# A change to a kernel

A Trainium2 kernel in raw Bass. Each change is traced through the code before it is run; then its result is given, and at the end why.

## The kernel

This version passes the check below. Parts that the changes do not touch are left out, as marked.

~~~python
from contextlib import ExitStack
import concourse.bass as bass
import numpy as np
from concourse import mybir
P = 128
BANK = 512
ALU = mybir.AluOpType
ACT = mybir.ActivationFunctionType
AX = mybir.AxisListType
F32 = mybir.dt.float32
F32R = mybir.dt.float32r
BF16 = mybir.dt.bfloat16
I32 = mybir.dt.int32
# ... lines 14 to 33 left out
):
    B, S, D = x_in.shape
    IT = w1.shape[0]
    INTER = IT * P
    RANK = c2_w.shape[0]
    DH = wo.shape[0]
    E = experts
    R = a_w.shape[2] - E
    SEG = 32
    KD = D // P
# ... lines 44 to 50 stand in the diff
    EPS = 1e-5
    QK_SCALE = float(DH) ** -0.5
    Q = P // 4
    assert D == BANK and S == BANK and DH == P and RANK <= Q and E <= Q and R * 2 == P and IT % 2 == 0
    x_rows = x_in.rearrange("b (t p) d -> b p t d", p=P)
    out_rows = out.rearrange("b (t p) d -> b p t d", p=P)
    mid = nc.dram_tensor("mid_state", (B, S, D), F32, kind="Internal").ap()
    mid_rows = mid.rearrange("b (t p) d -> b p t d", p=P)
    ctx = ExitStack()
    with ctx:
        def sem(name):
            return ctx.enter_context(nc.semaphore(name))
        class Span:
            def __init__(self, start):
                self.start = self.end = start
            def take(self, name, shape, dt=F32):
                t = nc.alloc_sbuf_tensor_at(name, shape, dt, offset=self.end)
                size = int(np.prod(shape[1:])) * mybir.dt.size(dt)
                self.end += -(-size // 32) * 32
                return t
        def raw_at(name, shape, offset):
# ... lines 72 to 83 stand in the diff
        xT_hi = both.take("xT_hi", [P, KD, S], F32R)
        xT_lo = both.take("xT_lo", [P, KD, S], F32R)
        bn = both.take("bn", [P, TT, 6])
        mean_var = both.take("mean_var", [P, TT, 2])
        rstd = both.take("rstd", [P, TT])
        bias_a = both.take("bias_a", [P, D])
        bias_b = both.take("bias_b", [P, D])
        bqkv_col = both.take("bqkv_col", [P, 3])
        comb = both.take("comb", [P, TT, 2 * Q])
# ... lines 93 to 104 left out
        c1_nat = span_c.take("c1_nat", [P, KD, RANK])
# ... lines 106 to 109 left out
        ws_hi = span_s.take("ws_hi", [P, KD, D], F32R)
        ws_raw = raw_at("ws_raw", [P, KD, D], span_s.end)
        ws_lo = span_s.take("ws_lo", [P, KD, D], F32R)
# ... lines 113 to 122 left out
        w1_raw = raw_at("w1_raw", [P, IT, KD, P], span_1l.end)
# ... lines 124 to 148 left out
        assert next_1h.end <= span_1h.end and next_1l.end <= span_1l.end
        assert next_2h.end <= span_2h.end and next_2l.end <= span_2l.end
        span_t = Span(span_2l.end)
        c2_stack = span_t.take("c2_stack", [P, INTER], F32R)
        t_stack = span_t.take("t_stack", [P, S], F32R)
        eq = span_t.take("eq", [P, BANK], BF16)
        first = span_t.take("first", [P, 2, TT, S], BF16)
# ... lines 156 to 165 stand in the diff
        qk_hi = rest_t.take("qk_hi", [P, 2, S], F32R)
        qk_lo = rest_t.take("qk_lo", [P, 2, S], F32R)
# ... lines 168 to 178 stand in the diff
        ld_c1 = sem("ld_c1")
        ld_c2 = sem("ld_c2")
        ld_mask = sem("ld_mask")
        ld_ws0 = sem("ld_ws0")
        ld_w1 = [sem(f"ld_w1_{i}") for i in range(IT)]
# ... lines 184 to 193 left out
        c2_zero = sem("c2_zero")
        c2_hi = sem("c2_hi")
        c2_split = sem("c2_split")
        ws_hi_done = sem("ws_hi_done")
        ws_split = sem("ws_split")
# ... lines 199 to 202 left out
        mask_sum = sem("mask_sum")
        mask_cnt = sem("mask_cnt")
        mask_on = sem("mask_on")
        ws0_masked = sem("ws0_masked")
# ... lines 207 to 213 stand in the diff
        xT_done = sem("xT_done")
        t_done = sem("t_done")
# ... lines 216 to 218 left out
        s0_read = sem("s0_read")
        s_biased = sem("s_biased")
        sel_done = sem("sel_done")
        seg_max = sem("seg_max")
        sel_eq = sem("sel_eq")
        sel_count = sem("sel_count")
        turns = sem("turns")
        ld_first = [sem(f"ld_first_{tt}") for tt in range(TT)]
        up_done = sem("up_done")
        relu_done = sem("relu_done")
        h_masked = sem("h_masked")
        h_hi_done = sem("h_hi_done")
        h_split = sem("h_split")
# ... lines 232 to 287 left out
        def transpose_rows(pe, g, tt, l1=False):
            pe.wait_ge(xn_ready, g * TT + tt + 1)
            for k in range(KD):
                last = nc.tensor.transpose(rows_bank(g, tt, l1)[:, k * P:(k + 1) * P],
                                           x_tile[:, tt, k * P:(k + 1) * P], ident[:])
            last.then_inc(xT_tr, 1)
        def rows_hi(act, g, tt, l1=False):
            act.wait_ge(xT_tr, g * TT + tt + 1)
            nc.scalar.activation(xT_hi[:, :, tt * P:(tt + 1) * P],
                                 rows_bank(g, tt, l1)[:].rearrange("p (k t) -> p k t", k=KD), ACT.Copy).then_inc(xT_hi_done, 1)
        def rows_lo(dve, g, tt, l1=False):
            dve.wait_ge(xT_hi_done, g * TT + tt + 1)
            cols = slice(tt * P, (tt + 1) * P)
            nc.vector.tensor_tensor(xT_lo[:, :, cols], rows_bank(g, tt, l1)[:].rearrange("p (k t) -> p k t", k=KD),
                                    xT_hi[:, :, cols].bitcast(F32), ALU.subtract).then_inc(xT_done, 1)
        def rows_stats(dve, g, tt):
# ... lines 304 to 323 stand in the diff
        def gate_sum(gp, g, tt):
            if tt == 0:
                gp.wait_ge(ld_res, g * 16 + 16)
            gp.wait_ge(s_free, g * TT + tt + 1 + TT)
            nc.gpsimd.tensor_tensor(g_tile[:, tt, :], g_tile[:, tt, :], x_res[:, tt, :], ALU.add).then_inc(rows_done, 1)
# ... lines 329 to 331 left out
        def half(i):
            return slice(i * D // 2, (i + 1) * D // 2)
# ... lines 334 to 340 stand in the diff
                last = nc.tensor.matmul(dst, a, b, start=(start and n == 0), stop=(stop and n == len(mms) - 1))
            return last
# ... lines 343 to 356 stand in the diff
        sc = [banks[4], banks[5]]
        tr = [banks[6], banks[7]]
        NROUTE = 19
# ... lines 360 to 382 stand in the diff
                sp.dma_start(bqkv_col[:], bqkv.rearrange("(j p) -> p j", p=P)).then_inc(ld_l1_small, 16)
# ... lines 384 to 389 stand in the diff
                    sp.dma_start(wqkv_raw[:], wqkv).then_inc(ld_wqkv, 16)
                    sp.dma_start(a_raw[:], a_w).then_inc(ld_wqkv, 16)
                    sp.wait_ge(s_biased, CH * TT)
                    sp.dma_start(bias_a[:], bo.rearrange("(a n) -> a n", a=1).to_broadcast([P, D])).then_inc(ld_bo, 16)
                    sp.wait_ge(up_done, (CH - 1) * IT + KD + 1)
                    sp.dma_start(base_raw[:], base_w).then_inc(ld_base, 16)
                    sp.dma_start(wo_raw[:], wo).then_inc(ld_base, 16)
                    for i in range(2):
                        part = slice(i * KE // 2, (i + 1) * KE // 2)
# ... lines 399 to 409 left out
            def chunk(c, source):
# ... lines 411 to 421 left out
                else:
                    for i in range(2):
                        sp.wait_ge(end_done, i + 1)
                        sp.dma_start(out_rows[c][:, TT - 1, half(i)], g_tile[:, TT - 1, half(i)]).then_inc(st_out, 16)
                    sp.wait_ge(st_out, CH * TT * 16 + 16)
            with sp.Fori(0, CH - 1) as c:
                chunk(c, mid_rows[c + 1])
# ... lines 429 to 444 stand in the diff
            def w2_rest(it):
                gp.wait_ge(w2_hi, it + 1)
                nc.gpsimd.tensor_tensor(w2_lo_t[:, it, :], w2_raw[:, it, :], w2_hi_t[:, it, :].bitcast(F32),
                                        ALU.subtract).then_inc(w2_lo, 1)
# ... lines 449 to 457 left out
            def head(c):
                for tt in range(TT):
                    gp.wait_ge(s0_read, c * TT + tt + 1)
                    nc.gpsimd.tensor_tensor(s_tile[:, tt, :], s_tile[:, tt, :], bias_a[:], ALU.add).then_inc(s_biased, 1)
            def next_layer():
                gp.wait_ge(t_done, CH)
                gp.memset(pick_raw[:], 0.0).then_inc(pick_ready, 1)
                for q in range(2):
                    gp.wait_ge(pick_ready, q + 1)
                    sq = pick_raw[:].rearrange("e k (h r) -> e k h r", r=R)
                    gp.affine_select(out=sq, in_=sq, compare_op=ALU.not_equal, fill=1.0, base=-q * Q,
                                     pattern=[[-EPT, KE], [-1, EPT], [0, R]], channel_multiplier=1).then_inc(pick_ready, 1)
# ... lines 470 to 490 left out
            def body(c, last):
                if last:
                    next_layer()
                rows_rstd(gp, c + 1)
                if last:
                    next_b()
                gp.wait_ge(s_biased, c * TT + TT)
                for tt in range(TT):
                    gate_product(gp, c, tt)
                for tt in range(TT):
                    gate_sum(gp, c, tt)
# ... lines 502 to 519 left out
        def _(act):
            def t_round(c):
                act.wait_ge(t_done, c + 1)
                nc.scalar.activation(t_stack[:], sels[0][:], ACT.Copy).then_inc(t_hi, 1)
            def s_read(c, tt):
                act.wait_ge(s0_done, c * TT + tt + 1)
                act.wait_ge(s_free, c * TT + tt + 1)
                nc.scalar.activation(s_tile[:, tt, :], s_bank(c, tt)[:], ACT.Copy, scale=0.5).then_inc(s0_read, 1)
# ... lines 528 to 543 stand in the diff
            def w2_round(it):
                act.wait_ge(ld_w2[it], 16)
                nc.scalar.activation(w2_hi_t[:, it, :], w2_raw[:, it, :], ACT.Copy).then_inc(w2_hi, 1)
            def next_layer(it):
                if it == 4:
                    act.wait_ge(ld_wqkv, 2 * 16)
                    nc.scalar.activation(wqkv_hi[:], wqkv_raw[:], ACT.Copy).then_inc(wqkv_hi_done, 1)
                    nc.scalar.activation(a_hi[:], a_raw[:], ACT.Copy).then_inc(wqkv_hi_done, 1)
                if it == KD + 3:
                    act.wait_ge(ld_base, 2 * 16)
                    for k in range(2):
                        nc.scalar.activation(base_hi[:, k, :], base_raw[:, k, :], ACT.Copy).then_inc(base_hi_done, 1)
                if it == KD + 4:
                    for k in range(2, KD):
                        nc.scalar.activation(base_hi[:, k, :], base_raw[:, k, :], ACT.Copy).then_inc(base_hi_done, 1)
                    nc.scalar.activation(wo_hi[:], wo_raw[:], ACT.Copy).then_inc(base_hi_done, 1)
                if it >= IT - 4:
                    i = it - (IT - 4)
# ... lines 562 to 600 stand in the diff
                    t_round(c + 1)
                act.wait_ge(down_done, c * IT + IT)
# ... lines 603 to 627 stand in the diff
                nc.scalar.activation(probs[:, tt, :], sc[tt % 2][:], ACT.Exp, bias=s_neg[:, tt:tt + 1], scale=QK_SCALE,
                                     accum_out=p_sum[:, tt:tt + 1]).then_inc(exp_done, 1)
            def prods_hi(c, kt):
                act.wait_ge(prod_done, c * KE + kt + 1)
                nc.scalar.activation(prod_hi[:, kt, :], prod[:, kt % 3, :], ACT.Copy).then_inc(prod_hi_done, 1)
# ... lines 633 to 638 left out
            def chunk(c, is_first, last):
# ... lines 640 to 681 left out
                else:
                    for i in range(2):
                        act.wait_ge(end_g, i + 1)
                        nc.scalar.activation(probs[:, TT - 1, half(i)], g_tile[:, TT - 1, half(i)], ACT.Tanh,
# ... lines 686 to 688 left out
                chunk(c, False, False)
# ... lines 690 to 727 stand in the diff
                nc.vector.tensor_tensor(part, c2_f[2 * Q:3 * Q, C2_PARTS[i]], part.bitcast(F32),
                                        ALU.subtract).then_inc(c2_split, 1)
            def t_rest(c):
                dve.wait_ge(t_hi, c + 1)
                nc.vector.tensor_tensor(t_stack[Q:2 * Q, :], sels[0][Q:2 * Q, :], t_stack[Q:2 * Q, :].bitcast(F32),
                                        ALU.subtract).then_inc(t_split, 1)
            def select(c, p, tt):
                select_largest(c, p, tt)
                select_count(c, p, tt)
            def select_largest(c, p, tt):
                n = p * TT + tt
                segs = PW[p] // SEG
                got = sels[n % 2][:, 0:PW[p]].rearrange("p (s n) -> p s n", n=SEG)
                dve.wait_ge(sel_done, c * NSEL + n + 1)
                nc.vector.reduce_max(seg_top[:, 0:segs], got, AX.X).then_inc(seg_max, 1)
                dve.wait_ge(seg_max, c * NSEL + n + 1)
                nc.vector.tensor_tensor(eq[:, 0:PW[p]].rearrange("p (s n) -> p s n", n=SEG), got,
                                        seg_top[:, 0:segs, None].to_broadcast([P, segs, SEG]),
                                        ALU.is_equal).then_inc(sel_eq, 1)
            def select_count(c, p, tt):
                n = p * TT + tt
                dve.wait_ge(sel_eq, c * NSEL + n + 1)
                turned = c * PIECES + p
                if not (isinstance(turned, int) and turned == 0):
                    dve.wait_ge(ld_first[tt], turned * 16)
                nc.vector.tensor_tensor_scan(counts[:, tt, 0:PW[p]], restart[:, 0:PW[p]], eq[:, 0:PW[p]], 0.0,
                                             ALU.mult, ALU.add).then_inc(sel_count, 1)
# ... lines 755 to 788 stand in the diff
                    t_rest(c + 1)
                for tt in range(TT):
                    dve.wait_ge(tanh_done, c * TT + tt + 1)
                    nc.vector.scalar_tensor_tensor(g_tile[:, tt, :], g_tile[:, tt, :], 1.0, acc[tt][:],
# ... lines 793 to 819 stand in the diff
                steps = [0]
# ... lines 821 to 902 left out
            def chunk(c, is_first, last):
# ... lines 904 to 933 left out
                for tt in range(TT):
# ... lines 935 to 937 left out
                    if tt == TT - 1 and last:
# ... lines 939 to 942 left out
                    silu(c, tt)
# ... lines 944 to 952 stand in the diff
                chunk(c, False, False)
            chunk(CH - 1, False, True)
        @block.tensor
        def _(pe):
            def rank_product():
                for k in range(KD):
                    for x in (xT_hi, xT_lo):
# ... lines 960 to 967 stand in the diff
            def select(c, p, tt):
                n = p * TT + tt
                if n == 0:
                    pe.wait_ge(t_split, c + 1)
# ... lines 972 to 982 stand in the diff
                                      for k in range(KD)]).then_inc(up_done, 1)
            def down_product(it, tts):
                pe.wait_ge(w2_lo, it + 1)
                for tt in tts:
                    last = three(acc[tt][:], [(h_hi[:, it % 2, rows(tt)], h_lo[:, it % 2, rows(tt)],
# ... lines 988 to 1009 stand in the diff
                pe.wait_ge(relu_done, c * IT + IT - 1)
                transpose_rows(pe, c + 1, 2)
                pe.wait_ge(relu_done, c * IT + IT)
                transpose_rows(pe, c + 1, 3)
                pe.wait_ge(h_split, c * IT + IT - 1)
                down_product(IT - 2, range(TT)).then_inc(down_done, 1)
                pe.wait_ge(h_split, c * IT + IT)
                down_product(IT - 1, range(0, 2))
                if not last:
# ... lines 1019 to 1043 stand in the diff
                body(c, False, False)
                head(c + 1)
            body(CH - 1, False, True)
# ... lines 1047 to 1057 left out
            def base(c, tt, k0=0, k1=KD):
# ... lines 1059 to 1062 left out
            def lora(c, tt, k0, k1):
                pe.wait_ge(prod_split, c * KE + k1)
                last = three(y[tt % 2][:], [(prod_hi[:, k, rows(tt)], prod_lo[:, k, rows(tt)], b_hi[:, k, :], b_lo[:, k, :])
# ... lines 1066 to 1184 left out
def kernel(**inputs):
    import concourse.bacc as bacc
    from concourse.bass_utils import run_bass_kernel_spmd
    x, w1, w2 = (np.asarray(inputs[n]) for n in ("L0_attn_data", "L0_ffn_w1", "L0_ffn_w2t"))
    D = x.shape[-1]
    KD, IT = D // P, w1.shape[0] // P
# ... lines 1191 to 1193 left out
    E, _, R = lora_b.shape
# ... lines 1195 to 1224 left out
~~~

## The check

Each version is built for the chip and then run in the instruction-level simulator with its race detector on. The run must end, and the outputs must be finite and agree with the reference within bounds. A version can fail by a data race, a semaphore race, a deadlock, NaN or inf, wrong values, a read of memory that it has not written, or a refusal by the build. The simulator fills memory that was never written with NaN and refuses most reads of bytes that still belong to an earlier tile. The race detector takes semaphore waits and drains, with what follows from them, as order. Queue order serves between TensorE's matmuls and transposes, except in the row-tile case below; on another engine it does not order a compute instruction's write after an earlier compute instruction's read, whatever the distance. It also counts as data races, when nothing orders them, two engines on one PSUM bank and 32-partition quadrant, reads included; two matmuls from different row tiles of one tiling mode into one bank and quadrant; and two Pool instructions in which different Q7 cores both read or both write the same 16 partitions, the cores being counted from each operand's start partition. A wait on an engine's compute instruction covers its earlier compute instructions. Most reads of SBUF or PSUM bytes last written under another tensor's name are refused, padding included.

## Change 1, to the kernel above

~~~diff
--- before.py
+++ after.py
@@ -44,7 +44,10 @@
     TT = S // P
     CH = B
     PIECES = -(-INTER // BANK)
-    PW = [min(BANK, INTER - p * BANK) for p in range(PIECES)]
+    PW = [INTER - BANK * (PIECES - 1)] + [BANK] * (PIECES - 1)
+    PO = [sum(PW[:p]) for p in range(PIECES)]
+    AT = [(p, j) for p in range(PIECES) for j in range(PW[p] // P)]
+    NEXT = [(p, tt) for p in range(1, PIECES) for tt in range(S // P)][2:]
     KE = E * R // P
     EPT = P // R
     SCALING = 32.0 / 64.0
@@ -72,12 +75,11 @@
             return nc.alloc_sbuf_tensor_at(name, shape, F32, offset=offset)
         both = Span(-(-nc.sbuf_base // 64) * 64)
         ident = both.take("ident", [P, P])
-        ident_bf = both.take("ident_bf", [P, P], BF16)
         restart = both.take("restart", [P, BANK], BF16)
         restart_e = both.take("restart_e", [P, TT * E])
         neg_half = both.take("neg_half", [P, TT])
-        eps = both.take("eps", [P, TT])
         x_tile = both.take("x_tile", [P, TT, D])
+        x_res_at = both.end
         x_res = both.take("x_res", [P, TT, D])
         s_tile = both.take("s_tile", [P, TT, D])
         g_tile = both.take("g_tile", [P, TT, D])
@@ -156,10 +158,9 @@
         counts = span_t.take("counts", [P, TT, BANK], BF16)
         seg_top = span_t.take("seg_top", [P, BANK // SEG])
         h = span_t.take("h", [P, 2, S])
-        before_h = Span(span_t.end)
         h_hi = span_t.take("h_hi", [P, 2, S], F32R)
         h_lo = span_t.take("h_lo", [P, 2, S], F32R)
-        mask_nat = before_h.take("mask_nat", [P, KD, D], I32)
+        mask_nat = nc.alloc_sbuf_tensor_at("mask_nat", [P, KD, D], I32, offset=x_res_at)
         rest_t = Span(span_2l.end)
         probs = rest_t.take("probs", [P, TT, S])
         qkv = rest_t.take("qkv", [P, 3, S])
@@ -168,11 +169,15 @@
         v_hi = rest_t.take("v_hi", [P, TT, DH], F32R)
         v_lo = rest_t.take("v_lo", [P, TT, DH], F32R)
         prod = rest_t.take("prod", [P, 3, S])
-        assert max(span_t.end, before_h.end, rest_t.end) <= nc.sbuf_usable_end
+        assert max(span_t.end, rest_t.end) <= nc.sbuf_usable_end
         banks = [ctx.enter_context(nc.psum_tensor(f"bank{i}", [P, BANK], F32)) for i in range(8)]
-        consts_gp = sem("consts_gp")
-        consts_dve = sem("consts_dve")
-        ld_x_first = sem("ld_x_first")
+        ident_in = sem("ident_in")
+        neg_half_in = sem("neg_half_in")
+        restart_in = sem("restart_in")
+        restart_e_in = sem("restart_e_in")
+        seg_in = sem("seg_in")
+        comb_in = sem("comb_in")
+        ld_x_first = [sem(f"ld_x_first_{tt}") for tt in range(TT - 1)]
         ld_x = sem("ld_x")
         ld_res = sem("ld_res")
         st_rows = sem("st_rows")
@@ -207,7 +212,8 @@
         half_bias = sem("half_bias")
         stats_in = sem("stats_in")
         stats = sem("stats")
-        rstd_step = sem("rstd_step")
+        var_eps = sem("var_eps")
+        rstd_done = sem("rstd_done")
         xn_ready = sem("xn_ready")
         xT_tr = sem("xT_tr")
         xT_hi_done = sem("xT_hi_done")
@@ -304,20 +310,38 @@
             if tt == 0:
                 dve.wait_ge(ld_x, g * 16 + 16)
             nc.vector.bn_stats(bn[:, tt, :], x_tile[:, tt, :]).then_inc(stats_in, 1)
-        def rows_moments():
+        def rows_moments(dve, g):
+            dve.wait_ge(stats_in, g * TT + TT)
             for tt in range(TT):
-                last = nc.vector.bn_aggr(mean_var[:, tt, :], bn[:, tt, :])
-            last.then_inc(stats, 1)
+                nc.vector.bn_aggr(mean_var[:, tt, :], bn[:, tt, :]).then_inc(stats, 1)
+            dve.wait_ge(stats, g * TT + TT)
+            nc.vector.tensor_scalar(mean_var[:, :, 1], mean_var[:, :, 1], EPS, None, ALU.add).then_inc(var_eps, 1)
         def rows_rstd(gp, g):
-            gp.wait_ge(stats, g + 1)
-            nc.gpsimd.tensor_tensor(rstd[:], mean_var[:, :, 1], eps[:], ALU.add).then_inc(rstd_step, 1)
-            gp.wait_ge(rstd_step, g * 2 + 1)
-            nc.gpsimd.tensor_tensor(rstd[:], rstd[:], neg_half[:], ALU.pow).then_inc(rstd_step, 1)
-        def rows_norm(dve, g, tts=range(TT)):
-            dve.wait_ge(rstd_step, g * 2 + 2)
-            for tt in tts:
-                nc.vector.tensor_scalar(x_tile[:, tt, :], x_tile[:, tt, :], mean_var[:, tt, 0:1],
-                                        rstd[:, tt:tt + 1], ALU.subtract, ALU.mult).then_inc(xn_ready, 1)
+            gp.wait_ge(var_eps, TT + g)
+            nc.gpsimd.tensor_tensor(rstd[:], mean_var[:, :, 1], neg_half[:], ALU.pow).then_inc(rstd_done, 1)
+        def first_rstd(gp, tt):
+            gp.wait_ge(stats, tt + 1)
+            nc.gpsimd.tensor_scalar(rstd[:, tt:tt + 1], mean_var[:, tt, 1:2], EPS, -0.5, ALU.add, ALU.pow)                .then_inc(rstd_done, 1)
+        def rows_norm(dve, g):
+            dve.wait_ge(rstd_done, TT + g)
+            for tt in range(TT):
+                rows_scale(tt)
+        def rows_scale(tt):
+            nc.vector.tensor_scalar(x_tile[:, tt, :], x_tile[:, tt, :], mean_var[:, tt, 0:1],
+                                    rstd[:, tt:tt + 1], ALU.subtract, ALU.mult).then_inc(xn_ready, 1)
+        def first_rows(dve):
+            for tt in range(TT + 1):
+                if tt < TT:
+                    dve.wait_ge(ld_x if tt == TT - 1 else ld_x_first[tt], 16)
+                    nc.vector.bn_stats(bn[:, tt, :], x_tile[:, tt, :]).then_inc(stats_in, 1)
+                    dve.wait_ge(stats_in, tt + 1)
+                    nc.vector.bn_aggr(mean_var[:, tt, :], bn[:, tt, :]).then_inc(stats, 1)
+                    dve.wait_ge(stats, tt + 1)
+                    nc.vector.tensor_scalar(mean_var[:, tt, 1:2], mean_var[:, tt, 1:2], EPS, None, ALU.add)\
+                        .then_inc(var_eps, 1)
+                if tt:
+                    dve.wait_ge(rstd_done, tt)
+                    rows_scale(tt - 1)
         def gate_product(gp, g, tt):
             gp.wait_ge(silu_done, g * TT + tt + 1)
             nc.gpsimd.tensor_tensor(g_tile[:, tt, :], g_tile[:, tt, :], s_tile[:, tt, :], ALU.mult).then_inc(s_free, 1)
@@ -334,7 +358,7 @@
         def rows(tt):
             return slice(tt * P, (tt + 1) * P)
         def s_bank(c, tt):
-            return acc[tt] if isinstance(c, int) and c == 0 else up[tt % 2]
+            return up[1 - tt % 2] if isinstance(c, int) and c == 0 else up[tt % 2]
         def three(dst, pairs, start=True, stop=True):
             mms = [(a, b) for ah, al, bh, bl in pairs for a, b in ((ah, bh), (ah, bl), (al, bh))]
             for n, (a, b) in enumerate(mms):
@@ -343,14 +367,18 @@
         seg_ones = g_tile[:, 0, 0:P]
         row_cnt = g_tile[:, 0, P:2 * P]
         on = g_tile[:, 0, 2 * P:3 * P]
-        c2_f = first[:].bitcast(F32).rearrange("p a t n -> p (a t n)")[:, 0:INTER]
-        C2_PARTS = [slice(0, BANK), slice(BANK, INTER)]
+        c2_f = s_tile[:].rearrange("p t d -> p (t d)")[:, 0:INTER]
+        C2_PARTS = [slice(0, PW[0]), slice(PW[0], INTER)]
         up = [banks[0], banks[1]]
         acc = [banks[2 + tt] for tt in range(TT)]
         sels = [banks[6], banks[7]]
-        mask_bank = banks[5]
+        warm_bank = banks[5]
         NSEL = PIECES * TT
         MB = D // SEG
+        WARM = 14
+        WS_AT = (5, 6)
+        MASK_N = TT * NEXT[WS_AT[0] - 1][0] + NEXT[WS_AT[0] - 1][1]
+        S_AT = (9, 11)
         logits = qkv[R:R + E, 2, :]
         pj = [banks[0], banks[1]]
         y = [banks[2], banks[3]]
@@ -360,23 +388,21 @@
         block = ctx.enter_context(nc.Block())
         @block.sync
         def _(sp):
-            for q in range(2):
-                sp.dma_start(x_tile[:, 2 * q:2 * q + 2, :], x_rows[0][:, 2 * q:2 * q + 2, :])\
-                    .then_inc(ld_x if q else ld_x_first, 16)
-                if q == 0:
-                    sp.dma_start(c1_nat[:], c1_w).then_inc(ld_c1, 16)
-            sp.dma_start(mask_nat[:], mask).then_inc(ld_mask, 16)
+            for tt in range(TT):
+                sp.dma_start(x_tile[:, tt, :], x_rows[0][:, tt, :]).then_inc(ld_x if tt == TT - 1 else ld_x_first[tt], 16)
+            sp.dma_start(c1_nat[:], c1_w).then_inc(ld_c1, 16)
+            for it in range(2):
+                sp.dma_start(w1_raw[:, it], w1[it]).then_inc(ld_w1[it], 16)
             sp.wait_ge(c2_zero, 1)
             for q in range(4):
                 sp.dma_start(c2_f[q * Q:q * Q + RANK, :], c2_w).then_inc(ld_c2, 16)
-            sp.dma_start(w1_raw[:, 0], w1[0]).then_inc(ld_w1[0], 16)
-            sp.dma_start(ws_raw[:], w_s0).then_inc(ld_ws0, 16)
-            sp.dma_start(w1_raw[:, 1], w1[1]).then_inc(ld_w1[1], 16)
             for it in range(2, IT + 2):
                 if it < IT:
                     sp.dma_start(w1_raw[:, it], w1[it]).then_inc(ld_w1[it], 16)
                 sp.dma_start(w2_raw[:, it - 2], w2[it - 2]).then_inc(ld_w2[it - 2], 16)
                 if it == 4:
+                    sp.dma_start(mask_nat[:], mask).then_inc(ld_mask, 16)
+                    sp.dma_start(ws_raw[:], w_s0).then_inc(ld_ws0, 16)
                     sp.dma_start(bias_a[:], b_s0.rearrange("(a n) -> a n", a=1).to_broadcast([P, D])).then_inc(ld_bias, 16)
             sp.dma_start(bias_b[:], base_b.rearrange("(a n) -> a n", a=1).to_broadcast([P, D])).then_inc(ld_l1_small, 16)
             with nc.allow_non_contiguous_dma(reason="three short columns"):
@@ -384,6 +410,7 @@
             def chunk(c, source, last):
                 sp.wait_ge(xT_tr, c * TT + TT)
                 sp.dma_start(x_tile[:], source).then_inc(ld_x, 16)
+                sp.wait_ge(mask_sum, 1)
                 sp.dma_start(x_res[:], x_rows[c]).then_inc(ld_res, 16)
                 if last:
                     sp.wait_ge(s0_done, CH * TT)
@@ -429,16 +456,25 @@
             chunk(CH - 1, None)
         @block.gpsimd
         def _(gp):
-            gp.memset(ident[:], 0.0).then_inc(consts_gp, 1)
-            gp.memset(ident_bf[:], 0.0).then_inc(consts_gp, 1)
-            gp.memset(neg_half[:], -0.5).then_inc(consts_gp, 1)
-            gp.memset(eps[:], EPS).then_inc(consts_gp, 1)
-            gp.wait_ge(consts_gp, 4)
-            for m in (ident, ident_bf):
-                gp.affine_select(out=m[:], in_=m[:], compare_op=ALU.not_equal, fill=1.0, base=0,
-                                 pattern=[[-1, P]], channel_multiplier=1).then_inc(consts_gp, 1)
+            gp.memset(ident[:], 0.0).then_inc(ident_in, 1)
+            gp.wait_ge(ident_in, 1)
+            gp.affine_select(out=ident[:], in_=ident[:], compare_op=ALU.not_equal, fill=1.0, base=0,
+                             pattern=[[-1, P]], channel_multiplier=1).then_inc(ident_in, 1)
+            gp.memset(neg_half[:], -0.5).then_inc(neg_half_in, 1)
+            gp.memset(c2_f, 0.0).then_inc(c2_zero, 1)
+            gp.wait_ge(neg_half_in, 1)
+            first_rstd(gp, 0)
+            gp.memset(seg_ones, 0.0).then_inc(seg_in, 1)
+            gp.memset(restart_e[:], 2.0).then_inc(restart_e_in, 1)
+            gp.memset(comb[:], 0.0).then_inc(comb_in, 1)
+            gp.wait_ge(seg_in, 1)
+            for q in range(4):
+                gp.memset(g_tile[q * Q:(q + 1) * Q, 0, q * Q:(q + 1) * Q], 1.0).then_inc(seg_in, 1)
+            gp.wait_ge(restart_e_in, 1)
+            gp.memset(restart_e[:].rearrange("p (s n) -> p s n", n=E)[:, :, 0:1], 0.0).then_inc(restart_e_in, 1)
             gp.sem_inc(s_free, TT)
-            rows_rstd(gp, 0)
+            for tt in range(1, TT):
+                first_rstd(gp, tt)
             def w1_rest(it):
                 gp.wait_ge(w1_hi, it + 1)
                 nc.gpsimd.tensor_tensor(w1_lo_t[:, it], w1_raw[:, it], w1_hi_t[:, it].bitcast(F32), ALU.subtract).then_inc(w1_lo, 1)
@@ -528,16 +564,27 @@
             def turn_counts(c, p, tt):
                 act.wait_ge(sel_count, c * NSEL + p * TT + tt + 1)
                 if p >= 2:
-                    act.wait_ge(h_masked, c * IT + 4 * (p - 1))
+                    act.wait_ge(h_masked, c * IT + PO[p - 1] // P)
                 elif not (isinstance(c, int) and c == 0):
                     act.wait_ge(h_masked, c * IT)
                 act.sem_inc(turns, 1)
                 act.dma_start_transpose(first[:, p % 2, 0:PW[p] // P, rows(tt)], counts[:, tt, 0:PW[p]])\
                     .then_inc(ld_first[tt], 16)
             def head(c):
-                for tt in range(TT):
+                for tt in range(2):
                     s_read(c, tt)
-                    turn_counts(c, 0, tt)
+                    turn_counts(c, 0, 2 * tt)
+                    turn_counts(c, 0, 2 * tt + 1)
+                for tt in range(2, TT):
+                    s_read(c, tt)
+                turn_counts(c, 1, 0)
+                turn_counts(c, 1, 1)
+                relu(c, 0)
+            def relu(c, it):
+                act.wait_ge(up_done, c * IT + it + 1)
+                if it >= 2:
+                    act.wait_ge(h_split, c * IT + it - 1)
+                nc.scalar.activation(h[:, it % 2, :], up[it % 2][:], ACT.Relu).then_inc(relu_done, 1)
             def w1_round(it):
                 act.wait_ge(ld_w1[it], 16)
                 nc.scalar.activation(w1_hi_t[:, it], w1_raw[:, it], ACT.Copy).then_inc(w1_hi, 1)
@@ -562,39 +609,23 @@
                     act.wait_ge(ld_b[i // 2], 16)
                     for k in range(2 * i, 2 * i + 2):
                         nc.scalar.activation(b_hi[:, k, :], b_raw[:, k, :], ACT.Copy).then_inc(b_hi_done, 1)
-            def body(c, first, last):
+            def body(c, begun, last):
                 for it in range(IT):
-                    act.wait_ge(up_done, c * IT + it + 1)
-                    if it >= 2:
-                        act.wait_ge(h_split, c * IT + it - 1)
-                    nc.scalar.activation(h[:, it % 2, :], up[it % 2][:], ACT.Relu).then_inc(relu_done, 1)
-                    if it == 1:
-                        turn_counts(c, 1, 0)
-                    if first:
-                        if it == 0:
-                            for k in range(KD):
-                                act.wait_ge(ws0_masked, k + 1)
-                                nc.scalar.activation(ws_hi[:, k, :], ws_raw[:, k, :], ACT.Copy).then_inc(ws_hi_done, 1)
-                            w1_round(2)
-                            w2_round(0)
-                            w1_round(3)
-                            w2_round(1)
-                            head(c)
-                        if it + 4 < IT:
-                            w1_round(it + 4)
-                        if it + 2 < IT:
-                            w2_round(it + 2)
-                    if last:
-                        next_layer(it)
                     if it == IT - 1:
                         for tt in range(2):
                             rows_hi(act, c + 1, tt)
+                    elif it + 1 >= begun:
+                        relu(c, it + 1)
+                    if last:
+                        next_layer(it)
                     act.wait_ge(h_masked, c * IT + it + 1)
                     if it >= 2:
                         act.wait_ge(down_done, c * IT + it - 1)
                     nc.scalar.activation(h_hi[:, it % 2, :], h[:, it % 2, :], ACT.Copy).then_inc(h_hi_done, 1)
-                    if 0 < it < 4 * (PIECES - 1):
-                        turn_counts(c, it // 4 + 1, it % 4)
+                    if begun == 2:
+                        first_chunk(it)
+                    elif it < len(NEXT):
+                        turn_counts(c, *NEXT[it])
                 for tt in range(2, TT):
                     rows_hi(act, c + 1, tt)
                 if not last:
@@ -603,25 +634,57 @@
                 act.wait_ge(g_free, c + 1)
                 for tt in range(TT):
                     nc.scalar.activation(g_tile[:, tt, :], acc[tt][:], ACT.Tanh, scale=0.5).then_inc(tanh_done, 1)
+            def first_chunk(it):
+                if it < 2:
+                    turn_counts(0, 1, 2 * it)
+                    w1_round(it + 4)
+                    w2_round(it + 1)
+                    turn_counts(0, 1, 2 * it + 1)
+                    return
+                if it < len(NEXT):
+                    turn_counts(0, *NEXT[it])
+                if it + 4 < IT:
+                    w1_round(it + 4)
+                if it + 1 < IT:
+                    w2_round(it + 1)
+                if it in WS_AT:
+                    for k in range(2):
+                        k += 2 * (it - WS_AT[0])
+                        act.wait_ge(ws0_masked, k + 1)
+                        nc.scalar.activation(ws_hi[:, k, :], ws_raw[:, k, :], ACT.Copy).then_inc(ws_hi_done, 1)
+                if it + 2 in S_AT:
+                    for tt in range(2):
+                        s_read(0, 2 * S_AT.index(it + 2) + tt)
             act.wait_ge(ld_c1, 16)
             act.wait_ge(c1_zero, 1)
             for q in range(4):
                 last_hi = nc.scalar.activation(c1_stack[:, :, q * Q:q * Q + RANK], c1_nat[:], ACT.Copy)
             last_hi.then_inc(c1_hi, 1)
-            for tt in range(TT):
-                rows_hi(act, 0, tt)
+            rows_hi(act, 0, 0)
+            rows_hi(act, 0, 1)
             w1_round(0)
+            rows_hi(act, 0, 2)
+            rows_hi(act, 0, 3)
+            w1_round(1)
             act.wait_ge(ld_c2, 4 * 16)
             nc.scalar.activation(c2_stack[:, C2_PARTS[0]], c2_f[:, C2_PARTS[0]], ACT.Copy).then_inc(c2_hi, 1)
             t_round(0)
-            w1_round(1)
+            w1_round(2)
             nc.scalar.activation(c2_stack[:, C2_PARTS[1]], c2_f[:, C2_PARTS[1]], ACT.Copy).then_inc(c2_hi, 1)
-            body(0, True, False)
+            relu(0, 0)
+            turn_counts(0, 0, 0)
+            turn_counts(0, 0, 1)
+            w1_round(3)
+            relu(0, 1)
+            turn_counts(0, 0, 2)
+            turn_counts(0, 0, 3)
+            w2_round(0)
+            body(0, 2, False)
             head(1)
             with act.Fori(1, CH - 1) as c:
-                body(c, False, False)
+                body(c, 1, False)
                 head(c + 1)
-            body(CH - 1, False, True)
+            body(CH - 1, 1, True)
             def probs_exp(c, tt):
                 act.wait_ge(neg_max, c * TT + tt + 1)
                 act.wait_ge(silu_done, (c + CH - 1) * TT + tt + 1)
@@ -690,38 +753,40 @@
             chunk(CH - 1, False, True)
         @block.vector
         def _(dve):
-            nc.vector.memset(restart[:], 2.0).then_inc(consts_dve, 1)
-            nc.vector.memset(restart_e[:], 2.0).then_inc(consts_dve, 1)
-            nc.vector.memset(c2_f, 0.0).then_inc(c2_zero, 1)
             nc.vector.memset(c1_stack[:].bitcast(F32), 0.0).then_inc(c1_zero, 1)
-            nc.vector.memset(seg_ones, 0.0).then_inc(consts_dve, 1)
-            nc.vector.memset(comb[:], 0.0).then_inc(consts_dve, 1)
-            dve.wait_ge(consts_dve, 4)
-            nc.vector.memset(restart[:].rearrange("p (s n) -> p s n", n=SEG)[:, :, 0:1], 0.0).then_inc(consts_dve, 1)
-            nc.vector.memset(restart_e[:].rearrange("p (s n) -> p s n", n=E)[:, :, 0:1], 0.0).then_inc(consts_dve, 1)
-            for q in range(4):
-                nc.vector.memset(g_tile[q * Q:(q + 1) * Q, 0, q * Q:(q + 1) * Q], 1.0).then_inc(consts_dve, 1)
+            nc.vector.memset(restart[:], 2.0).then_inc(restart_in, 1)
+            dve.wait_ge(restart_in, 1)
+            nc.vector.memset(restart[:].rearrange("p (s n) -> p s n", n=SEG)[:, :, 0:1], 0.0).then_inc(restart_in, 1)
             dve.sem_inc(y_read, TT)
             dve.sem_inc(o_read, TT)
+            first_rows(dve)
             dve.wait_ge(c1_hi, 1)
             lo_rows = c1_stack[:, :, 3 * Q:3 * Q + RANK]
             nc.vector.tensor_tensor(lo_rows, c1_nat[:], lo_rows.bitcast(F32), ALU.subtract).then_inc(c1_split, 1)
-            dve.wait_ge(ld_x_first, 16)
-            for tt in range(2):
-                nc.vector.bn_stats(bn[:, tt, :], x_tile[:, tt, :]).then_inc(stats_in, 1)
-            dve.wait_ge(ld_x, 16)
-            for tt in range(2, TT):
-                nc.vector.bn_stats(bn[:, tt, :], x_tile[:, tt, :]).then_inc(stats_in, 1)
-            dve.wait_ge(stats_in, TT)
-            rows_moments()
-            rows_norm(dve, 0)
             for tt in range(TT):
                 rows_lo(dve, 0, tt)
-            dve.wait_ge(ld_mask, 16)
-            dve.wait_ge(consts_dve, 10)
-            with nc.allow_low_precision(reason="counts of ones"):
-                nc.vector.reduce_sum(row_cnt[:, 0:KD * MB].rearrange("p (k n) -> p k n", k=KD),
-                                     mask_nat[:].rearrange("p k (n s) -> p k n s", s=SEG), AX.X).then_inc(mask_sum, 1)
+            def mask_counts():
+                dve.wait_ge(ld_mask, 16)
+                dve.wait_ge(seg_in, 5)
+                with nc.allow_low_precision(reason="counts of ones"):
+                    nc.vector.reduce_sum(row_cnt[:, 0:KD * MB].rearrange("p (k n) -> p k n", k=KD),
+                                         mask_nat[:].rearrange("p k (n s) -> p k n s", s=SEG), AX.X).then_inc(mask_sum, 1)
+            def mask_switch():
+                dve.wait_ge(mask_cnt, 1)
+                nc.vector.tensor_scalar(on[:, 0:KD * MB], sels[MASK_N % 2][:, 0:KD * MB], 0.0, None, ALU.is_gt)\
+                    .then_inc(mask_on, 1)
+            def mask_ws(ks):
+                dve.wait_ge(mask_on, 1)
+                dve.wait_ge(ld_ws0, 16)
+                for k in ks:
+                    part = ws_raw[:, k, :].rearrange("p (n s) -> p n s", s=SEG)
+                    nc.vector.tensor_tensor(part, part, on[:, k * MB:(k + 1) * MB][:, :, None].to_broadcast([P, MB, SEG]),
+                                            ALU.mult).then_inc(ws0_masked, 1)
+            def ws_rest(ks):
+                for k in ks:
+                    dve.wait_ge(ws_hi_done, k + 1)
+                    nc.vector.tensor_tensor(ws_lo[:, k, :], ws_raw[:, k, :], ws_hi[:, k, :].bitcast(F32),
+                                            ALU.subtract).then_inc(ws_split, 1)
             def c2_rest(i):
                 dve.wait_ge(c2_hi, i + 1)
                 part = c2_stack[2 * Q:3 * Q, C2_PARTS[i]]
@@ -755,34 +820,47 @@
             def head(c):
                 for tt in range(TT):
                     select(c, 0, tt)
-            def body(c, last):
+                for tt in range(2):
+                    select(c, 1, tt)
+            def body(c, opening, last):
                 for it in range(IT):
-                    if 0 < it < 4 * (PIECES - 1):
-                        select(c, it // 4 + 1, it % 4)
+                    todo = [(1, 2 * it), (1, 2 * it + 1)] if opening and it < 2 else NEXT[it:it + 1]
                     dve.wait_ge(relu_done, c * IT + it + 1)
-                    if it % 4 == 0:
+                    p, j = AT[it]
+                    if j == 0:
                         for tt in range(TT):
-                            dve.wait_ge(ld_first[tt], (c * PIECES + it // 4 + 1) * 16)
-                    nc.vector.scalar_tensor_tensor(h[:, it % 2, :], first[:, it // 4 % 2, it % 4, :], 1.0, h[:, it % 2, :],
+                            dve.wait_ge(ld_first[tt], (c * PIECES + p + 1) * 16)
+                    nc.vector.scalar_tensor_tensor(h[:, it % 2, :], first[:, p % 2, j, :], 1.0, h[:, it % 2, :],
                                                    ALU.is_equal, ALU.mult).then_inc(h_masked, 1)
                     if it == IT - 1:
                         for tt in range(2):
                             rows_lo(dve, c + 1, tt)
                     if IT - 8 <= it < IT - 4:
                         rows_stats(dve, c + 1, it - (IT - 8))
-                    if it == IT - 4:
-                        dve.wait_ge(stats_in, (c + 1) * TT + TT)
-                    if it == 0:
-                        select_largest(c, 1, 0)
+                    if opening and it == WS_AT[0] - 1:
+                        mask_switch()
+                    if todo:
+                        select_largest(c, *todo[0])
                     dve.wait_ge(h_hi_done, c * IT + it + 1)
                     nc.vector.tensor_tensor(h_lo[:, it % 2, :], h[:, it % 2, :], h_hi[:, it % 2, :].bitcast(F32),
                                             ALU.subtract).then_inc(h_split, 1)
-                    if it == 0:
-                        select_count(c, 1, 0)
+                    if todo:
+                        select_count(c, *todo[0])
+                    if todo[1:]:
+                        select(c, *todo[1])
                     if it == IT - 4:
-                        rows_moments()
+                        rows_moments(dve, c + 1)
                     if it == IT - 2:
                         rows_norm(dve, c + 1)
+                    if opening:
+                        if it == WS_AT[0] - 2:
+                            mask_counts()
+                        if it == WS_AT[0] - 1:
+                            mask_ws(range(0, 2))
+                        if it == WS_AT[0]:
+                            mask_ws(range(2, 4))
+                        if it in (WS_AT[0] + 1, WS_AT[0] + 2):
+                            ws_rest(range(2 * (it - WS_AT[0] - 1), 2 * (it - WS_AT[0] - 1) + 2))
                 for tt in range(2, TT):
                     rows_lo(dve, c + 1, tt)
                 if not last:
@@ -793,27 +871,15 @@
                                                    ALU.add, ALU.mult).then_inc(silu_done, 1)
             c2_rest(0)
             t_rest(0)
-            dve.wait_ge(mask_cnt, 1)
-            nc.vector.tensor_scalar(on[:, 0:KD * MB], mask_bank[:, 0:KD * MB], 0.0, None, ALU.is_gt).then_inc(mask_on, 1)
-            dve.wait_ge(mask_on, 1)
-            dve.wait_ge(ld_ws0, 16)
-            for k in range(KD):
-                part = ws_raw[:, k, :].rearrange("p (n s) -> p n s", s=SEG)
-                nc.vector.tensor_tensor(part, part, on[:, k * MB:(k + 1) * MB][:, :, None].to_broadcast([P, MB, SEG]),
-                                        ALU.mult).then_inc(ws0_masked, 1)
+            for tt in range(TT):
+                select(0, 0, tt)
             c2_rest(1)
-            for k in range(KD):
-                dve.wait_ge(ws_hi_done, k + 1)
-                nc.vector.tensor_tensor(ws_lo[:, k, :], ws_raw[:, k, :], ws_hi[:, k, :].bitcast(F32),
-                                        ALU.subtract).then_inc(ws_split, 1)
-            dve.wait_ge(c2_split, 2)
-            head(0)
-            body(0, False)
+            body(0, True, False)
             head(1)
             with dve.Fori(1, CH - 1) as c:
-                body(c, False)
+                body(c, False, False)
                 head(c + 1)
-            body(CH - 1, True)
+            body(CH - 1, False, True)
             def wide(a):
                 return a[:, :, None].to_broadcast([P, TT, E])
             def route(c):
@@ -944,9 +1010,8 @@
                     if tt == 0 and not last:
                         for t in range(TT):
                             rows_stats(dve, c + CH + 1, t)
-                        dve.wait_ge(stats_in, (c + CH + 1) * TT + TT)
                     if tt == 1 and not last:
-                        rows_moments()
+                        rows_moments(dve, c + CH + 1)
                         rows_norm(dve, c + CH + 1)
             chunk(0, True, False)
             with dve.Fori(1, CH - 1) as c:
@@ -960,8 +1025,11 @@
                         last = nc.tensor.matmul(sels[0][:], c1_stack[:, k, :], x[:, k, :], start=(k == 0 and x is xT_hi),
                                                 stop=(k == KD - 1 and x is xT_lo))
                 last.then_inc(t_done, 1)
-            def s_product(c, tt, early=False):
-                if not early and tt >= 2:
+            def s_product(c, tt):
+                if isinstance(c, int) and c == 0:
+                    pe.wait_ge(ws_split, KD)
+                    pe.wait_ge(relu_done, S_AT[tt // 2] - 1 + tt % 2)
+                elif tt >= 2:
                     pe.wait_ge(s0_read, c * TT + tt - 1)
                 three(s_bank(c, tt)[:], [(xT_hi[:, k, rows(tt)], xT_lo[:, k, rows(tt)], ws_hi[:, k, :], ws_lo[:, k, :])
                                       for k in range(KD)]).then_inc(s0_done, 1)
@@ -972,11 +1040,11 @@
                 elif n >= 2:
                     pe.wait_ge(sel_eq, c * NSEL + n - 1)
                 nc.tensor.matmul(sels[n % 2][:, 0:PW[p]], t_stack[:, rows(tt)],
-                                 c2_stack[:, p * BANK:p * BANK + PW[p]], start=True, stop=True).then_inc(sel_done, 1)
-            def up_product(c, it, early=False):
+                                 c2_stack[:, PO[p]:PO[p] + PW[p]], start=True, stop=True).then_inc(sel_done, 1)
+            def up_product(c, it):
                 if it >= 2:
                     pe.wait_ge(relu_done, c * IT + it - 1)
-                elif not early:
+                elif not (isinstance(c, int) and c == 0):
                     pe.wait_ge(s0_read, c * TT + TT - 1 + it)
                 pe.wait_ge(w1_lo, it + 1)
                 three(up[it % 2][:], [(w1_hi_t[:, it, k, :], w1_lo_t[:, it, k, :], xT_hi[:, k, :], xT_lo[:, k, :])
@@ -988,22 +1056,53 @@
                                                w2_hi_t[:, it, :], w2_lo_t[:, it, :])], start=(it == 0), stop=(it == IT - 1))
                 return last
             def head(c):
-                for tt in range(TT):
-                    select(c, 0, tt)
-                    s_product(c, tt)
+                select(c, 0, 0)
+                select(c, 0, 1)
+                s_product(c, 0)
+                select(c, 0, 2)
+                select(c, 0, 3)
+                s_product(c, 1)
+                select(c, 1, 0)
+                select(c, 1, 1)
+                s_product(c, 2)
+                s_product(c, 3)
+                up_product(c, 0)
+            def first_chunk(it):
+                if it == 1:
+                    select(0, 0, 2)
+                    select(0, 0, 3)
+                elif it < 4:
+                    if it == 2:
+                        pe.wait_ge(c2_split, 2)
+                    select(0, 1, 2 * (it - 2))
+                    select(0, 1, 2 * (it - 2) + 1)
+                elif it <= len(NEXT):
+                    if it - 1 == WS_AT[0] - 1:
+                        pe.wait_ge(mask_sum, 1)
+                        pe.wait_ge(sel_eq, MASK_N - 1)
+                        nc.tensor.matmul(sels[MASK_N % 2][:, 0:KD * MB], seg_ones, row_cnt[:, 0:KD * MB],
+                                         start=True, stop=True).then_inc(mask_cnt, 1)
+                        pe.wait_ge(mask_on, 1)
+                    select(0, *NEXT[it - 1])
             def body(c, first, last):
-                if not first:
-                    up_product(c, 0)
                 for it in range(1, IT):
-                    if not (first and it == 1):
-                        up_product(c, it)
-                    if (it - 1) // 4 + 1 < PIECES:
-                        select(c, (it - 1) // 4 + 1, (it - 1) % 4)
+                    if first and it in S_AT:
+                        s_product(0, 2 * S_AT.index(it))
+                        s_product(0, 2 * S_AT.index(it) + 1)
+                    if first and it - 1 in S_AT:
+                        pe.wait_ge(s0_read, 2 * S_AT.index(it - 1) + 2)
+                    elif first and it in S_AT:
+                        pe.wait_ge(s0_read, 2 * S_AT.index(it) + 1)
+                    up_product(c, it)
+                    if first:
+                        first_chunk(it)
+                    elif it <= len(NEXT):
+                        select(c, *NEXT[it - 1])
                     if it >= 2:
                         pe.wait_ge(h_split, c * IT + it - 1)
-                        if first and it == 2:
-                            pe.wait_ge(s0_read, TT)
                         down_product(it - 2, range(TT)).then_inc(down_done, 1)
+                        if first and it == 3:
+                            select(0, *NEXT[2])
                 pe.wait_ge(sel_eq, c * NSEL + NSEL)
                 for tt in range(2):
                     transpose_rows(pe, c + 1, tt)
@@ -1019,25 +1118,19 @@
                     pe.wait_ge(xT_done, (c + 1) * TT + TT)
                     rank_product()
                 down_product(IT - 1, range(2, TT)).then_inc(down_done, 1)
-            pe.wait_ge(consts_gp, 6)
+            pe.wait_ge(restart_in, 2)
+            for _ in range(WARM):
+                nc.tensor.matmul(warm_bank[:], restart[:, 0:P], restart[:], start=True, stop=True)
+            pe.wait_ge(ident_in, 2)
             for tt in range(TT):
                 transpose_rows(pe, 0, tt)
             pe.wait_ge(c1_split, 1)
             pe.wait_ge(xT_done, TT)
             rank_product()
-            pe.wait_ge(mask_sum, 1)
-            nc.tensor.matmul(mask_bank[:, 0:KD * MB], seg_ones, row_cnt[:, 0:KD * MB],
-                             start=True, stop=True).then_inc(mask_cnt, 1)
-            up_product(0, 0, True)
+            up_product(0, 0)
             pe.wait_ge(c2_split, 1)
             select(0, 0, 0)
-            up_product(0, 1, True)
-            pe.wait_ge(ws_split, KD)
-            for tt in range(TT):
-                s_product(0, tt, True)
-                if tt < TT - 1:
-                    select(0, 0, tt + 1)
-            pe.wait_ge(c2_split, 2)
+            select(0, 0, 1)
             body(0, True, False)
             head(1)
             with pe.Fori(1, CH - 1) as c:
~~~

### Trace

1. The hunks, in order.
- Shapes: `PW` puts the short piece first; `PO`, `AT` and `NEXT` are new.
- Buffers: `ident_bf` and `eps` go; `mask_nat` moves onto `x_res`; `c2_f` moves onto `s_tile`.
- Semaphores: `consts_*` and `rstd_step` split into `ident_in`, `neg_half_in`, `restart_in`, `restart_e_in`, `seg_in`, `comb_in`, `var_eps`, `rstd_done`; `ld_x_first` becomes a list.
- Row statistics: `rows_moments`, `rows_rstd` and `rows_norm` rewritten; `first_rstd`, `rows_scale` and `first_rows` new, touching `mean_var`, `rstd`, `x_tile`.
- PSUM: `s_bank(0, tt)` moves to the `up` banks; the mask product moves into `sels`; `warm_bank` is bank 5.
- SP: per-tile loads, mask and `ws_raw` later, `sp.wait_ge(mask_sum, 1)` before `x_res`.
- Pool: memsets taken over. ACT, DVE and PE: first chunk interleaved through `first_chunk`, `mask_*`, `ws_rest`, `relu`.

2. Shapes. IT is not printed. `AT` and the piece order suit IT = 14, INTER = 1792: `PW = [256, 512, 512, 512]`, `PO = [0, 256, 768, 1280]`, `NEXT` has 10 entries and `AT` 14. `c2_f` takes 1792 of the 2048 floats of `s_tile`. `turn_counts` for p = 2 waits `h_masked` 6 (`PO[1]//P` = 2, so h_masked ≥ 2), which covers piece 0's two uses of `first[:, 0]`. Correction: the value is 2, not 6, and two uses are exactly what piece 0 has. It holds.

3. `mask_nat` on `x_res`: 4·512·4 = 8192 bytes each. The only reader is `reduce_sum`, which increments `mask_sum`; SP waits for it before loading `x_res`, the first write under that name. No clash.

4. `c2_f` on `s_tile`: Pool zeroes it, SP waits `c2_zero`, ACT waits `ld_c2`, DVE reads in `c2_rest`. Could `s_read(0, 0)` overwrite it before `c2_rest(1)`? `s_read` waits `s0_done`, whose matmul waits `ws_split` ≥ 4; those DVE instructions come after `c2_rest(1)` in the queue, and a wait covers earlier instructions of the engine. ACT's own reads precede `c2_hi`, which `c2_rest` waits for. Ordered.

5. The opening statistics. DVE runs, in `first_rows` at tt = 0:
`nc.vector.bn_aggr(mean_var[:, tt, :], bn[:, tt, :]).then_inc(stats, 1)`
`dve.wait_ge(stats, tt + 1)`
`nc.vector.tensor_scalar(mean_var[:, tt, 1:2], mean_var[:, tt, 1:2], EPS, None, ALU.add).then_inc(var_eps, 1)`
Pool runs, in `first_rstd(gp, 0)`:
`gp.wait_ge(stats, tt + 1)`
`nc.gpsimd.tensor_scalar(rstd[:, tt:tt + 1], mean_var[:, tt, 1:2], EPS, -0.5, ALU.add, ALU.pow)`
Both engines are released by the same value, `stats` = 1. DVE then writes `mean_var[:, 0, 1]` in place while Pool reads those very bytes. Is there anything between them? Pool's waits before it are `ident_in`, `neg_half_in` and `stats`, none of which follows the DVE write. DVE waits for `rstd_done` only after the write has been issued: `if tt: dve.wait_ge(rstd_done, tt)` comes in the next trip and concerns the previous tile. So neither read-before-write nor write-before-read is ordered.

6. Other trips of the same pair. At tt = 1, Pool waits `stats` ≥ 2, which `bn_aggr` of tile 1 gives; DVE's write to `mean_var[:, 1, 1]` follows the same value, and DVE waits `rstd_done` ≥ 1 afterwards, which is tile 0's. At tt = 3, `stats` = 4 releases both again. Four unordered pairs. The Trainium skill's page "Trainium Architecture — The Big Picture" says the engines are independent and synchronise only through semaphores, so no arbitration of the shared port stands in for one.

7. Could the pair be harmless because the same value is written? No: the write changes the variance by EPS, and Pool adds EPS itself, so it sees var + EPS or var + 2·EPS depending on time. The numerical effect of 1e-5 is small unless the variance is small. The later path differs: `rows_rstd` waits `var_eps` ≥ TT + g, which for g = 1 is 4 + 1, counting the four opening increments, so there the read follows the write. Of Pool's helpers, only the opening one waits on `stats`.

8. Pool memsets. `seg_ones` full memset, then `gp.wait_ge(seg_in, 1)` before the four quarter memsets, whose cores are counted from partitions 0, 32, 64, 96; `restart_e_in` and `ident_in` are waited likewise. `comb_in` has no printed wait, but DVE's `rstd_done` ≥ 2 comes from a Pool instruction after the `comb` memset. Closed by that wait.

9. First-chunk PSUM. `s_product(0, 0)` at it = 9 writes up[1] after `relu_done` ≥ 8, the relu of it = 7, that bank's last reader. tt = 1 writes up[0] after 9. Then `s0_read` ≥ 1 precedes `up_product(0, 9)`, and ≥ 2 precedes it = 10. At 11 the values are 10, 11, then 3 and 4. No bank is reused early. Warm-up matmuls into bank 5 are followed first by TensorE writes there, in queue order.

10. Deadlock of the first chunk. ACT at it = 7 runs relu(8) before `s_read(0, 0)` and `s_read(0, 1)`, so the waits 8 and 9 are met. `ws0_masked` 2 and 4 come from DVE at it = 4 and 5, ahead of ACT's copies at 5 and 6; `ws_rest` at 6 and 7 needs those copies and gives `ws_split` 4 before PE's it = 9. MASK_N uses `NEXT[4]` = (2, 2), n = 10, sels[0]; PE waits `sel_eq` ≥ 9, n = 8's comparison, and then `mask_on` before the select. Pool's place for `head(0)` among the w1 and w2 remainders is in left-out lines, so a cycle there cannot be decided.

11. Weighing. The unordered DVE write and Pool read of `mean_var[:, tt, 1]` are in the first instructions after the first tile lands, have no semaphore between them on any schedule, and precede every later hazard examined. The operands look legal, so the build should go through, and the race detector is expected to report `first_rstd` against `first_rows`. A small numerical shift would come only after that. The forecast is a data race.

Verdict before the run: it fails with a data race (chance of passing: 4 in 100).

### Result

The version was refused by the build.

~~~text
AssertionError: tensor_scalar on nc.gpsimd: op0=add and op1=pow must each be one of bypass, add, subtract, mult, max, min, is_equal, is_gt, is_ge, is_le, is_lt, the Pool engine's TENSOR_SCALAR op set (neuron-cc: NCC_IXCG966 "Instruction engine check failed (Pool)"; a bit-vector op pair is a Vector-engine-only form there, NCC_IBIR766). not_equal and the bit-vector ops run on nc.vector.tensor_scalar; divide, pow, mod and abs_max on neither engine's tensor_scalar
  line 1315, in kernel: block_mask_ffn_then_attention_lora_kernel(nc, *args, E)
  line 457, in block_mask_ffn_then_attention_lora_kernel: @block.gpsimd
  line 466, in _: first_rstd(gp, 0)
  line 324, in first_rstd: nc.gpsimd.tensor_scalar(rstd[:, tt:tt + 1], mean_var[:, tt, 1:2], EPS, -0.5, ALU.add, ALU.pow)                .then_inc(rstd_done, 1)
~~~

## Trying a fix

The build refuses the instruction of `first_rstd(gp, 0)`: a `tensor_scalar` on Pool with op0=add, op1=pow, and pow is on neither engine's `tensor_scalar` op set. The change introduced that helper; the same engine's `tensor_tensor` with `ALU.pow` and `neg_half` stood in `rows_rstd` before and still does. The repair has to supply the power by that form, which takes no second operation, so EPS must already be in the variance. `first_rows` adds it in place and increments `var_eps` once per tile, so Pool must wait for `var_eps` at `tt + 1`, not `stats`. That also orders the read which step 5 of the trace found racing, and with Pool's own addition gone EPS is not added twice. Keeping the DVE addition suits `rows_rstd`, whose `TT + g` counts the four opening increments. The other printed `tensor_scalar` calls are on DVE and use add, subtract, mult or is_gt.

~~~diff
--- before.py
+++ after.py
@@ -321,6 +321,6 @@
             nc.gpsimd.tensor_tensor(rstd[:], mean_var[:, :, 1], neg_half[:], ALU.pow).then_inc(rstd_done, 1)
         def first_rstd(gp, tt):
-            gp.wait_ge(stats, tt + 1)
-            nc.gpsimd.tensor_scalar(rstd[:, tt:tt + 1], mean_var[:, tt, 1:2], EPS, -0.5, ALU.add, ALU.pow)                .then_inc(rstd_done, 1)
+            gp.wait_ge(var_eps, tt + 1)
+            nc.gpsimd.tensor_tensor(rstd[:, tt:tt + 1], mean_var[:, tt, 1:2], neg_half[:, tt:tt + 1], ALU.pow).then_inc(rstd_done, 1)
         def rows_norm(dve, g):
             dve.wait_ge(rstd_done, TT + g)
~~~

The new form is the one `rows_rstd` builds with, `neg_half_in` is awaited before the first call, and DVE raises `var_eps` before waiting for that tile's `rstd_done`, so no cycle arises. Counts stay four and four. The main risk is a fault the refusal hid: the quarter memsets of `g_tile` start at partitions 32, 64 and 96 and have no wait against the `comb` memset, or the first-chunk order may stall. Chance of passing: 56 in 100.

The patched version failed with a data race.

~~~text
RaceCondition: Serialization hazard (Pool instruction with Q7 core 2 writing SBUF partitions 32-47 then Pool instruction with Q7 core 0 writing SBUF partitions 32-47): the earlier instruction is Pool instruction #13 and engine Pool is only synchronized with Pool instructions through #11 when the current instruction issues; two Q7 cores both reading, or both writing, the same 16 SBUF partitions at the same time can corrupt data and hang the Pool engine (seen on trn2 hardware). Make the Pool engine wait for the earlier instruction's completion before it issues the current one.
Earlier instruction:
I-345 :  PL Memset out=[dt.float32@comb_65_set:[[256, 128], [1, 256]]] mode=Const constant=0  update:S[comb_in]++1
Current instruction:
I-348 :  PL Memset out=[dt.float32@g_tile_56_set+65568:[[2048, 32], [1, 32]]] mode=Const constant=1065353216  update:S[seg_in]++1
~~~

### A second try, on top of the first

The first try cured its fault: the refusal is gone, and a hazard it hid now shows. I-345 is the `comb` memset over 128 partitions, so core 2 writes 32-47. I-348 is the `g_tile` memset of q = 1: 65568 is 32·2048 + 32, its start is partition 32, and core 0 writes 32-47. The only wait between them is `gp.wait_ge(seg_in, 1)`, which follows the `seg_ones` memset, three memsets before the quarters; the wait that step 8 trusts covers neither `restart_e` nor `comb`. The repair has to supply a wait for `comb_in` at 1, which covers the earlier Pool instructions too. The same slip follows: the strided `restart_e` memset spans all partitions while the quarters from 32, 64 and 96 may run, and `restart_e_in` at 1 does not cover them; `seg_in` at 5 does.

~~~diff
--- before.py
+++ after.py
@@ -469,7 +469,9 @@
             gp.memset(comb[:], 0.0).then_inc(comb_in, 1)
             gp.wait_ge(seg_in, 1)
+            gp.wait_ge(comb_in, 1)
             for q in range(4):
                 gp.memset(g_tile[q * Q:(q + 1) * Q, 0, q * Q:(q + 1) * Q], 1.0).then_inc(seg_in, 1)
             gp.wait_ge(restart_e_in, 1)
+            gp.wait_ge(seg_in, 5)
             gp.memset(restart_e[:].rearrange("p (s n) -> p s n", n=E)[:, :, 0:1], 0.0).then_inc(restart_e_in, 1)
             gp.sem_inc(s_free, TT)
~~~

Both new waits are for Pool instructions already issued, one increment for `comb_in` and 1 + 4 for `seg_in`, so they cannot block. With them every quarter memset has the full-width ones before and after it ordered, and the four quarters touch distinct partitions. What remains is the first chunk: a race or stall that rests on left-out Pool lines, or a missing wait in the new PE and ACT order. Chance of passing: 70 in 100.

The patched version passed the check.

The passing run confirms that `pow` as a `tensor_tensor` with `neg_half` builds and that the printed waits order the opening; the patched version was not run on a chip. The patch cures both faults and gives up some overlap of Pool's cores between memsets. `gp.wait_ge(seg_in, 5)` was not tested alone. With the new waits, `seg_in` at 1 and `restart_e_in` at 1 add no order. Quarter memsets left on DVE would be another place to mend.

## Why change 1 failed

Two rules decide. The first comes from the build's message: a Pool `tensor_scalar` takes both ops from a fixed set that lacks `pow`. Before the change the addition and the power were two `tensor_tensor` instructions, which are not bound by that set.

The second comes from the check and was hidden by the refusal. In a Pool instruction the Q7 cores are counted from the operand's start partition, and different cores may not both read, or both write, the same 16 partitions at once, even at different bytes. The Trainium skill's page "GPSIMD Engine Reference" states the ground for it: consecutive Pool instructions are no barrier between the cores. Before the change these memsets ran on DVE, so no Pool order was needed; the change moved them to Pool with waits on the target's own bytes alone.

On a chip. The build refuses this version, so no program exists and nothing reaches a chip.

The trace in hindsight. Step 5 quoted the refused instruction and weighed only its order; step 11 then said "The operands look legal", which no step had tested. Setting `ALU.add, ALU.pow` beside the removed `rows_rstd` would have raised the doubt: there the addition and the power were two `tensor_tensor` instructions with `eps` and `neg_half` tiles, and the new `rows_rstd` keeps that form for the power.

The race of steps 5 and 6 stands in the code: `stats` at tt + 1 releases both DVE's in-place write and Pool's read. It was not run, because the build refused first. The patched version lacks it, since Pool waits for `var_eps` there, and lacks the double EPS of step 7, since Pool no longer adds EPS itself.

Step 8 named the cores' start partitions and then asked only about memsets of the same tile. It had to list every Pool memset still open at the first quarter: `restart_e` and `comb` were, and the run after the first try reported `comb`. Its remark on `rstd_done` at 2 is sound for DVE's use of `comb`, but it says nothing of Pool's own cores.

To carry over. When a change fuses two Pool `tensor_tensor` instructions into one `tensor_scalar`, check each op against the set the builder allows for that instruction on that engine. When it moves instructions with differing start partitions to Pool, count the cores and look for a wait against every Pool instruction still open in which a different core reads the 16 partitions that the later one reads, or writes those that it writes, whatever its tile.
